# A change to a kernel

A Trainium2 kernel in Tile for eight cores. Each change is traced through the code before it is run; then its result is given, and at the end why.

## The kernel

This version passes the check below. Lines that stand in the diff are not repeated here, as marked.

~~~python
import numpy as np
import ml_dtypes
from concourse import mybir
F32 = mybir.dt.float32
BF = mybir.dt.bfloat16
ACT = mybir.ActivationFunctionType
ALU = mybir.AluOpType
GROUPS = [list(range(8))]
def input_shard_spec():
    c = ("core_a", "core_b", "hbm")
    return {
        "x": (None, c, None, None),
        "L0_tok_log_dt": (c,),
        "L0_tok_inv_A_real": (c, None),
        "L0_tok_A_imag": (c, None),
        "L0_tok_B_ri": (c, None, None),
    }
def _rev(v, bits):
    r = 0
    for i in range(bits):
        r |= ((v >> i) & 1) << (bits - 1 - i)
    return r
CONST_COLS = {}
def _consts():
    parts = []
    n = 0
    def put(name, a):
        nonlocal n
        CONST_COLS[name] = (n, n + a.shape[1])
        n += a.shape[1]
        parts.append(a.astype(np.float32))
    eye = np.eye(128)
    put("ident", eye)
    put("avg", np.full((128, 128), 1 / 256))
    cen = np.eye(256) - 1 / 256
    put("cen0", cen[0:128])
    put("cen1", cen[128:256])
    idx = np.arange(128) // 16
    m = (idx[:, None] == idx[None, :]).astype(np.float32)
    put("mask", np.concatenate([m, m], 1))
    pn = np.zeros((256, 256))
    for k in range(8):
        for t in range(2**k):
            pn[2**k - 1 + t, 2**k + _rev(t, k)] = 1
    put("pn0", pn[0:128])
    put("pn1", pn[128:256])
    pl = np.zeros((256, 256))
    for t in range(256):
        pl[t, _rev(t, 8)] = 1
    put("pl0", pl[0:128])
    put("pl1", pl[128:256])
    return np.concatenate(parts, 1).astype(ml_dtypes.bfloat16)
def kernel(tc, ins, outs):
    nc = tc.nc
    V, S, G, T = nc.vector, nc.scalar, nc.gpsimd, nc.tensor
    out = outs[0]
    table = _consts()
    ctab = nc.inline_tensor(table, name="const_table")
    S.add_instruction(mybir.InstLoadActFuncSet(name=nc.get_next_instruction_name(), act_func_set_id=6, ins=[], outs=[]))
    with (
        tc.sbuf_pool(name="sb", bufs=1) as sb,
        tc.psum_pool(name="ps", bufs=1) as pp,
    ):
        uid = [0]
        def sbt(shape, dt=BF, name=None):
            uid[0] += 1
            return sb.tile(shape, dt, name=name or f"t{uid[0]}", tag=name or f"t{uid[0]}")
        def bank(dt=F32, shape=None, tag="a"):
            uid[0] += 1
            return pp.tile(shape or [128, 512], dt, name=f"p{uid[0]}", tag=tag, bufs={"a": 4, "dbl": 1, "acc": 2}[tag])
        x = ins["x"]
        xin = sbt([128, 4, 128], BF, "xin")
        ain = sbt([32, 2, 2, 64], BF, "ain")
        bin_ = sbt([32, 128], BF, "bin")
        dup = lambda a: a.unsqueeze(1).to_broadcast([a.shape[0], 2, 64])
        ldt = sbt([128, 32], BF, "ldt")
        cs = sbt([128, table.shape[1]], BF, "cs")
        ld = nc.sync.dma_start
        ld(out=ain[:, 0], in_=dup(ins["L0_tok_inv_A_real"][:, :]))
# ... lines 80 to 86 stand in the diff
            return cs[:, s + a : (e if b is None else s + b)]
        wq_n = sbt([128, 6, 256], BF, "wq_n")
        ld(out=wq_n[:], in_=ins["L0_attn_qkv_w"][:, :].rearrange("(t p) c -> p t c", p=128))
        e_mask = CONST_COLS["mask"][1]
        ld(out=cs[:, 128:e_mask], in_=ctab[:, 128:e_mask])
        wp_n = sbt([128, 2, 256], BF, "wp_n")
        ld(out=wp_n[:], in_=ins["L0_attn_proj_w"][:, :].rearrange("(t p) c -> p t c", p=128))
        w1_n = sbt([128, 8, 256], BF, "w1_n")
# ... lines 95 to 100 stand in the diff
        ld(out=cs[:, e_mask:], in_=ctab[:, e_mask:])
        fq_n = sbt([128, 2, 256], BF, "fq_n")
        ld(out=fq_n[:], in_=ins["L0_ffn_Wq"][:, :].rearrange("(t p) c -> p t c", p=128))
        lv_n = sbt([128, 2, 256], BF, "lv_n")
# ... lines 105 to 110 stand in the diff
            return t
        lnh = const([128, 1], float(np.log(0.5)))
        U = sbt([128, 3, 8, 32], F32, "U")
        R = sbt([128, 3, 10, 32], F32, "R")
        P = sbt([128, 3, 6, 32], F32, "P")
        for z in (U, R):
            G.memset(z[:, 0:3:2, 0, :], 0.0)
            G.memset(z[:, 1, 0, :], 1.0)
# ... lines 119 to 140 stand in the diff
        wq = sbt([128, 2, 768], BF, "wq")
        wp = sbt([128, 2, 256], BF, "wp")
        wpc = sbt([128, 2, 256], BF, "wpc")
        w1 = sbt([128, 2, 1024], BF, "w1")
        w2 = sbt([128, 8, 256], BF, "w2")
        gc = sbt([128, 2, 257], BF, "gc")
        vw = sbt([128, 2, 256], BF, "vw")
        rp = sbt([128, 2, 256], BF, "rp")
        lvp = sbt([128, 2, 256], BF, "lvp")
        wot = sbt([128, 2, 256], BF, "wot")
        graw = sbt([128, 2, 256], BF, "graw")
        vcol = sbt([128, 20], F32, "vcol")
        vcolb = sbt([128, 12], BF, "vcolb")
        hb = sbt([128, 2], F32, "hb")
        b1col = sbt([128, 8], F32, "b1col")
        col = lambda i, kc: vcol[:, 2 * i + kc : 2 * i + kc + 1]
        def transposes(dst, srcs):
            n = len(srcs)
            pt = bank(BF, [128, 8, 128])
            for i, s_ in enumerate(srcs):
                T.transpose(out=pt[:, i, :], in_=s_, identity=ident)
            evac(dst, pt[:, 0:n, :])
        def prep():
            for kc in range(2):
                transposes(wq[:, kc, :].rearrange("p (a b) -> p a b", a=6), [wq_n[:, i, 128 * kc : 128 * kc + 128] for i in range(6)])
                yield
            pv = bank(BF, [128, 20])
            T.transpose(out=pv[:], in_=vec[:], identity=ident[0:20, 0:20])
            S.copy(vcol[:], pv[:])
            S.copy(vcolb[:], pv[:, 0:12])
            yield
            transposes(wp[:].rearrange("p k (a b) -> p (k a) b", a=2), [wp_n[:, i, 128 * kc : 128 * kc + 128] for kc in range(2) for i in range(2)])
            yield
            pt = bank()
            for kc in range(2):
                for oc in range(2):
                    T.matmul(pt[:, 256 * kc : 256 * kc + 256], lhsT=wp_n[:, oc, 128 * kc : 128 * kc + 128], rhs=C(f"cen{oc}"), start=oc == 0, stop=oc == 1)
            evac(wpc[:].rearrange("p a b -> p (a b)"), pt[:])
            yield
            for kc in range(2):
                transposes(w1[:, kc, :].rearrange("p (a b) -> p a b", a=8), [w1_n[:, i, 128 * kc : 128 * kc + 128] for i in range(8)])
                yield
            for oc in range(2):
                transposes(w2[:, :, 128 * oc : 128 * oc + 128], [w2_n[:, oc, 128 * i : 128 * i + 128] for i in range(8)])
                yield
            pr = bank()
            for e in range(2):
                T.matmul(pr[:, 256 * e : 256 * e + 256], lhsT=rt_n[:, 0, 128 * e : 128 * e + 128], rhs=C("pn0"), start=True, stop=False)
                T.matmul(pr[:, 256 * e : 256 * e + 256], lhsT=rt_n[0:127, 1, 128 * e : 128 * e + 128], rhs=C("pn1")[0:127], start=False, stop=True)
            evac(rp[:].rearrange("p a b -> p (a b)"), pr[:])
            yield
            pr = bank()
            for d in range(2):
                for k in range(2):
                    T.matmul(pr[:, 256 * d : 256 * d + 256], lhsT=lv_n[:, k, 128 * d : 128 * d + 128], rhs=C(f"pl{k}"), start=k == 0, stop=k == 1)
            evac(lvp[:].rearrange("p a b -> p (a b)"), pr[:])
            yield
            transposes(wot[:].rearrange("p d (o b) -> p (d o) b", o=2), [wo_n[:, o, 128 * d : 128 * d + 128] for d in range(2) for o in range(2)])
            yield
            pr = bank()
            for c in range(2):
                for e in range(2):
                    T.matmul(pr[:, 256 * c : 256 * c + 256], lhsT=fq_n[:, e, 128 * c : 128 * c + 128], rhs=rp[:, e, :], start=e == 0, stop=e == 1)
            evac(graw[:].rearrange("p a b -> p (a b)"), pr[:])
            yield
            pr = bank()
            for l in range(2):
                for d in range(2):
                    T.matmul(pr[:, 256 * l : 256 * l + 256], lhsT=lvp[:, d, 128 * l : 128 * l + 128], rhs=wot[:, d, :], start=d == 0, stop=d == 1)
            S.mul(vw[:].rearrange("p a b -> p (a b)"), pr[:], 1 / 256)
            yield
            pr = bank()
            for c in range(2):
# ... lines 214 to 246 stand in the diff
        S.mul(R[:, 1:3, 8, :], pb2[:], 2.0)
        S.mul(R[:, 0, 8, :], pb2[:, 1, :], -2.0)
        S.mul(P[:, 1:3, 0, :], pb2[:], 2.0)
        S.mul(P[:, 0, 0, :], pb2[:, 1, :], -2.0)
        crd = sbt([128, 16, 32], BF, "crd")
        cid = sbt([128, 16, 32], BF, "cid")
        for q, dst in enumerate((crd, cid)):
            pc = bank(BF, [128, 4, 128])
            for t in range(4):
                T.transpose(out=pc[:, t, :], in_=xd[:, t, q].rearrange("p d n -> p (d n)"), identity=ident)
            S.copy(dst[:].rearrange("p c h -> p (c h)"), pc[:].rearrange("p t c -> p (t c)"))
        w = sbt([128, 2, 32], F32, "w")
        V.tensor_mul(w[:], ai[:], hdt[:].unsqueeze(1).to_broadcast([128, 2, 32]))
        wsq = sbt([128, 2, 32], F32, "wsq")
        V.tensor_mul(wsq[:], w[:], w[:])
        ssum = sbt([128, 32], F32, "ssum")
        V.scalar_tensor_tensor(out=ssum[:], in0=wsq[:, 0, :], scalar=1.0, in1=wsq[:, 1, :], op0=ALU.add, op1=ALU.add)
        den = sbt([128, 32], F32, "den")
        V.scalar_tensor_tensor(out=den[:], in0=w[:, 0, :], scalar=2.0, in1=ssum[:], op0=ALU.mult, op1=ALU.add)
        nr = sbt([128, 32], F32, "nr")
        V.tensor_scalar(nr[:], ssum[:], -1.0, 2.0, ALU.mult, ALU.add)
        rec = sbt([128, 32], F32, "rec")
        V.reciprocal(rec[:], den[:])
        def cmul(E, dst, d0, xt, x0, n, yt, y0):
            tmp = sbt([128, 2, n, 32], F32)
            tmp2 = sbt([128, 2, n, 32], F32)
            yr = yt[:, 1:2, y0 : y0 + 1, :].to_broadcast([128, 2, n, 32])
            yi = yt[:, 2:3, y0 : y0 + 1, :].to_broadcast([128, 2, n, 32])
            E.tensor_tensor(tmp[:], xt[:, 1:3, x0 : x0 + n, :], yr, ALU.mult)
            E.tensor_tensor(tmp2[:], xt[:, 0:2, x0 : x0 + n, :], yi, ALU.mult)
            E.tensor_tensor(dst[:, 1:3, d0 : d0 + n, :], tmp[:], tmp2[:], ALU.add)
            if E is V:
# ... lines 279 to 298 stand in the diff
        PR = sbt([128, 4, 32], BF, "PR")
# ... lines 300 to 360 stand in the diff
            sq = sbt([128, 2, 256], BF, f"sq{b}")
            S.activation(sq[:], xc[:], ACT.Square)
            yield
            var = bank(F32, [128, 256])
            for j in range(2):
                T.matmul(var[:], lhsT=C("avg"), rhs=sq[:, j, :], start=j == 0, stop=j == 1)
            lnv = sbt([128, 2, 256], F32, f"lnv{b}")
# ... lines 368 to 400 stand in the diff
                for t in range(2):
# ... lines 402 to 407 stand in the diff
            for hf in range(2):
# ... lines 409 to 426 stand in the diff
            var = bank(F32, [128, 256])
            for j in range(2):
                T.matmul(var[:], lhsT=C("avg"), rhs=sq[:, j, :], start=j == 0, stop=j == 1)
            lnv = sbt([128, 256], F32, f"lnb{b}")
# ... lines 431 to 474 stand in the diff
            V.tensor_scalar(st[:, 1, :], st[:, 0, :], -4.0, 4e-5, ALU.mult, ALU.add)
            G.tensor_tensor(st[:, 2, :], st[:, 1, :], mhalf[:, 0:2], ALU.pow)
            for t in range(2):
                S.activation(th[:, t, :], lg[:, t, 0:256], ACT.Tanh, scale=st[:, 2, t : t + 1])
            V.tensor_scalar(G2[:, :, 1, :], th[:], 1.0, None, ALU.add)
            V.tensor_scalar(G2[:, :, 0, :], th[:], -1.0, 1.0, ALU.mult, ALU.add)
            yield
            prev = G2[:, :, :, 1:2].rearrange("p t s n -> p t (s n)")
            for k in range(1, 8):
                n = 2**k
                nx = sbt([128, 2, 2, n], BF, f"lp{b}{k}")
                V.tensor_tensor(nx[:], prev.unsqueeze(2).to_broadcast([128, 2, 2, n]), G2[:, :, :, n : 2 * n], ALU.mult)
# ... lines 487 to 498 stand in the diff
                for lc in range(2):
                    T.matmul(po[:], lhsT=lpT[:, lc, :], rhs=vw[:, lc, :], start=False, stop=lc == 1)
                ob = sbt([128, 256], BF, f"ob{b}{t}")
                V.tensor_tensor(ob[:], po[:], wob[:], ALU.add)
                every = sbt([128, 8, 256], BF, f"every{b}{t}")
                with tc.collective(replica_groups=GROUPS, shared_outs=[every[:]], sems=1) as cc:
                    (sem,) = cc.sems
                    inc = cc.remote_dma_broadcast_einops(every[:], ob[:], remote_sem=sem, repeat="R p f -> S p R f")
# ... lines 507 to 516 stand in the diff
~~~

## The check

Each version is built for the chip and then run in the instruction-level simulator with its race detector on. The run must end, and the outputs must be finite and agree with the reference within bounds. A version can fail by a data race, a semaphore race, a deadlock, NaN or inf, wrong values, a read of memory that it has not written, or a refusal by the build. The simulator fills memory that was never written with NaN and refuses most reads of bytes that still belong to an earlier tile. Tile gives a tile its slot at its first write; tiles of one tag take their slots in the order in which the code first writes them, while other ready work may be reordered; a deadlock over slots is found when the kernel is built.

## Change 1, to the kernel above

~~~diff
--- before.py
+++ after.py
@@ -80,7 +80,7 @@
         nc.scalar.dma_start(out=ain[:, 1], in_=dup(ins["L0_tok_A_imag"][:, :]))
         ld(out=cs[:, 0:128], in_=ctab[:, 0:128])
         nc.scalar.dma_start(out=ldt[:], in_=ins["L0_tok_log_dt"][:].unsqueeze(0).to_broadcast([128, 32]))
-        G.dma_start(out=bin_[:], in_=ins["L0_tok_B_ri"][:, :, :].rearrange("h n r -> h (n r)"))
+        ld(out=bin_[:], in_=ins["L0_tok_B_ri"][:, :, :].rearrange("h n r -> h (n r)"))
         ld(out=xin[:], in_=x[:, :, :, :].rearrange("(t c) h n r -> (c h) t (n r)", t=4))
         def C(name, a=0, b=None):
             s, e = CONST_COLS[name]
@@ -95,6 +95,10 @@
         ld(out=w1_n[:], in_=ins["L0_attn_fc1_w"][:, :].rearrange("(t p) c -> p t c", p=128))
         w2_n = sbt([128, 2, 1024], BF, "w2_n")
         ld(out=w2_n[:], in_=ins["L0_attn_fc2_w"][:, :].rearrange("(t p) c -> p t c", p=128))
+        vec = sbt([20, 128], BF, "vec")
+        for i, nme in enumerate(("norm1_g", "norm1_b", "norm2_g", "norm2_b", "proj_b", "fc2_b")):
+            ld(out=vec[2 * i : 2 * i + 2, :], in_=ins["L0_attn_" + nme][:].rearrange("(a b) -> a b", a=2))
+        ld(out=vec[12:20, :], in_=ins["L0_attn_fc1_b"][:].rearrange("(a b) -> a b", a=8))
         rt_n = sbt([128, 2, 256], BF, "rt_n")
         ld(out=rt_n[:, 0, :], in_=ins["L0_ffn_routers"][0:128, :])
         ld(out=rt_n[0:127, 1, :], in_=ins["L0_ffn_routers"][128:255, :])
@@ -105,6 +109,8 @@
         ld(out=lv_n[:], in_=ins["L0_ffn_leaf_values"][:, :].rearrange("(t p) c -> p t c", p=128))
         wo_n = sbt([128, 2, 256], BF, "wo_n")
         ld(out=wo_n[:], in_=ins["L0_ffn_Wout_w"][:, :].rearrange("(t p) c -> p t c", p=128))
+        wob = sbt([128, 256], BF, "wob")
+        ld(out=wob[:], in_=ins["L0_ffn_Wout_b"][:].unsqueeze(0).to_broadcast([128, 256]))
         def const(shape, v, dt=F32):
             t = sbt(shape, dt)
             G.memset(t[:], v)
@@ -119,22 +125,15 @@
         bd = sbt([32, 2, 2, 64], BF, "bd")
         xd = sbt([128, 4, 2, 2, 64], BF, "xd")
         ri = lambda a: a.rearrange("p (n r) -> p r n", r=2).unsqueeze(2).to_broadcast([a.shape[0], 2, 2, 64])
-        G.tensor_copy(bd[:], ri(bin_[:]))
-        for t in range(4):
-            G.tensor_copy(xd[:, t], ri(xin[:, t, :]))
-        vec = sbt([20, 128], BF, "vec")
-        for i, nme in enumerate(("norm1_g", "norm1_b", "norm2_g", "norm2_b", "proj_b", "fc2_b")):
-            G.dma_start(out=vec[2 * i : 2 * i + 2, :], in_=ins["L0_attn_" + nme][:].rearrange("(a b) -> a b", a=2))
-        G.dma_start(out=vec[12:20, :], in_=ins["L0_attn_fc1_b"][:].rearrange("(a b) -> a b", a=8))
-        wob = sbt([128, 256], BF, "wob")
-        G.dma_start(out=wob[:], in_=ins["L0_ffn_Wout_b"][:].unsqueeze(0).to_broadcast([128, 256]))
         eps5 = const([128, 1], 1e-5)
         eps6 = const([128, 1], 1e-6)
         eps10 = const([128, 1], 1e-10)
+        neg1 = const([128, 1], -1.0)
         mhalf = const([128, 4], -0.5)
+        ones = const([128, 512], 1.0, BF)
         vaug = sbt([128, 2, 2, 2, 256], BF, "vaug")
-        for b in range(2):
-            G.memset(vaug[:, b, :, :, 128:256], 1.0)
+        zp = sbt([128, 1024], BF, "zp")
+        G.memset(zp[:], 0.0)
         ident = C("ident")
         def evac(dst, src):
             S.copy(dst, src)
@@ -214,33 +213,55 @@
                 for e in range(2):
                     T.matmul(pr[:, 256 * c : 256 * c + 256], lhsT=C(f"cen{e}", 128 * c, 128 * c + 128), rhs=graw[:, e, :], start=e == 0, stop=e == 1)
             evac(gc[:, :, 0:256], pr[:].rearrange("p (a b) -> p a b", a=2))
-            G.memset(gc[:, :, 256:257], 1 / 256)
             yield
         prep_it = prep()
         def do_prep(n):
             for _ in range(n):
                 next(prep_it, None)
-        pbc = sbt([128, 2], F32, "pbc")
+        rows = sbt([64, 1024], F32, "rows")
+        rhi = sbt([64, 1024], BF, "rhi")
+        def bias_rows():
+            two = lambda i, kc: vcolb[:, 2 * i + kc : 2 * i + kc + 1].to_broadcast([128, 128])
+            for a in (0, 512):
+                pr = bank()
+                n = 512 if a == 0 else 256
+                for kc in range(2):
+                    T.matmul(pr[:, 0:n], lhsT=two(1, kc), rhs=wq[:, kc, a : a + n], start=kc == 0, stop=kc == 1)
+                if a == 0:
+                    S.activation(rows[:, 0:512], pr[0:64, :], ACT.Identity, bias=one1[0:64])
+                else:
+                    for kc in range(2):
+                        T.matmul(pr[:, 256:512], lhsT=two(4, kc), rhs=C(f"cen{kc}"), start=kc == 0, stop=kc == 1)
+                    S.copy(rows[:, 512:1024], pr[0:64, :])
+            G.tensor_copy(zp[0:1, :], rows[0:1, :])
+            G.tensor_copy(rhi[32:33, :], rows[32:33, :])
+            G.tensor_sub(zp[32:33, :], rows[32:33, :], rhi[32:33, :])
+            G.tensor_add(hb[:], vcol[:, 8:10], vcol[:, 10:12])
+        one1 = const([128, 1], 1.0)
         def bias_cols():
             pr = bank()
             for m in range(8):
                 for kc in range(2):
                     T.matmul(pr[:, m : m + 1], lhsT=w1[:, kc, 128 * m : 128 * m + 128], rhs=vcolb[:, 6 + kc : 7 + kc], start=kc == 0, stop=kc == 1)
-            for j in range(2):
-                for i in range(2):
-                    T.matmul(pr[:, 8 + j : 9 + j], lhsT=C(f"cen{i}", 128 * j, 128 * j + 128), rhs=vcolb[:, 8 + i : 9 + i], start=i == 0, stop=i == 1)
-            V.tensor_add(b1col[:], pr[:, 0:8], vcol[:, 12:20])
-            V.tensor_copy(pbc[:], pr[:, 8:10])
-            V.tensor_add(hb[:], vcol[:, 8:10], vcol[:, 10:12])
-            V.tensor_sub(hb[:], hb[:], pbc[:])
+            S.copy(b1raw[:], pr[:, 0:8])
+            G.tensor_add(b1col[:], b1raw[:], vcol[:, 12:20])
+        b1raw = sbt([128, 8], F32, "b1raw")
+        EN = mybir.EngineType
+        man = tc.manual_schedule(engines={EN.PE, EN.Activation, EN.DVE, EN.Pool})
+        man.__enter__()
+        V.tensor_copy(bd[:], ri(bin_[:]))
+        for t in range(4):
+            G.tensor_copy(xd[:, t], ri(xin[:, t, :]))
+        G.memset(vaug[:, :, :, :, 128:256], 1.0)
+        G.memset(gc[:, :, 256:257], 1 / 256)
         pa = bank(BF, [128, 2, 32])
         for q in range(2):
             T.transpose(out=pa[:, q, :], in_=ain[:, q].rearrange("h d n -> h (d n)"), identity=ident[0:32, 0:32])
         hdt = sbt([128, 32], F32, "hdt")
         ai = sbt([128, 2, 32], F32, "ai")
-        S.activation(hdt[:], ldt[:], ACT.Exp, bias=lnh[:])
         S.activation(ai[:, 0, :], pa[:, 0, :], ACT.Exp)
         S.copy(ai[:, 1, :], pa[:, 1, :])
+        S.activation(hdt[:], ldt[:], ACT.Exp, bias=lnh[:])
         pb2 = bank(BF, [128, 2, 32])
         for q in range(2):
             T.transpose(out=pb2[:, q, :], in_=bd[:, q].rearrange("h d n -> h (d n)"), identity=ident[0:32, 0:32])
@@ -279,20 +300,6 @@
                 E.scalar_tensor_tensor(out=dst[:, 0, d0 : d0 + n, :], in0=tmp[:, 1], scalar=-1.0, in1=tmp2[:, 1], op0=ALU.mult, op1=ALU.subtract)
             else:
                 E.tensor_scalar(dst[:, 0, d0 : d0 + n, :], dst[:, 2, d0 : d0 + n, :], -1.0, None, ALU.mult)
-        with tc.manual_schedule(engines={mybir.EngineType.DVE}):
-            V.tensor_mul(U[:, 1, 1, :], nr[:], rec[:])
-            V.scalar_tensor_tensor(out=U[:, 2, 1, :], in0=w[:, 1, :], scalar=2.0, in1=rec[:], op0=ALU.mult, op1=ALU.mult)
-            V.scalar_tensor_tensor(out=U[:, 0, 1, :], in0=w[:, 1, :], scalar=-2.0, in1=rec[:], op0=ALU.mult, op1=ALU.mult)
-            cmul(V, U, 2, U, 1, 1, U, 1)
-            cmul(V, U, 3, U, 1, 2, U, 2)
-            cmul(G, U, 5, U, 1, 3, U, 4)
-            cmul(V, R, 1, U, 4, 1, U, 4)
-            cmul(V, R, 2, R, 1, 1, R, 1)
-            cmul(V, R, 3, R, 1, 2, R, 2)
-            cmul(V, R, 9, R, 4, 1, R, 4)
-            cmul(V, P, 1, R, 8, 2, R, 9)
-            cmul(V, R, 5, R, 1, 3, R, 4)
-            cmul(V, P, 3, P, 0, 2, P, 2)
         US = sbt([128, 8, 32], BF, "US")
         UT = sbt([128, 8, 32], BF, "UT")
         RR = sbt([128, 2, 8, 32], BF, "RR")
@@ -300,61 +307,91 @@
         PI = sbt([128, 4, 32], BF, "PI")
         pv4 = lambda lo, k: P[lo : lo + 64, k].rearrange("p (a b) h -> p a b h", b=3)[:, :, 0:2, :]
         v4 = lambda t, lo: t[lo : lo + 64].rearrange("p (a b) h -> p a b h", b=2)
+        V.tensor_mul(U[:, 1, 1, :], nr[:], rec[:])
+        V.scalar_tensor_tensor(out=U[:, 2, 1, :], in0=w[:, 1, :], scalar=2.0, in1=rec[:], op0=ALU.mult, op1=ALU.mult)
+        V.scalar_tensor_tensor(out=U[:, 0, 1, :], in0=w[:, 1, :], scalar=-2.0, in1=rec[:], op0=ALU.mult, op1=ALU.mult)
+        cmul(V, U, 2, U, 1, 1, U, 1)
+        cmul(V, U, 3, U, 1, 2, U, 2)
+        cmul(G, U, 5, U, 1, 3, U, 4)
+        cmul(V, R, 1, U, 4, 1, U, 4)
+        cmul(V, R, 2, R, 1, 1, R, 1)
+        cmul(V, R, 3, R, 1, 2, R, 2)
+        cmul(V, R, 9, R, 4, 1, R, 4)
+        cmul(V, R, 5, R, 1, 3, R, 4)
+        cmul(V, P, 1, R, 8, 2, R, 9)
+        cmul(V, P, 3, P, 0, 2, P, 2)
+        do_prep(3)
         S.copy(US[0:64], U[0:64, 1])
+        S.copy(UT[64:128], U[64:128, 1])
         S.copy(US[64:128], U[64:128, 2])
         S.copy(UT[0:64], U[0:64, 0])
-        S.copy(UT[64:128], U[64:128, 1])
+        do_prep(2)
         S.copy(RR[:], R[:, 1:3, 0:8, :])
+        do_prep(2)
         S.copy(v4(PI, 0), pv4(0, 0))
         S.mul(v4(PI, 64), pv4(64, 1), -1.0)
         S.copy(v4(PR, 0), pv4(0, 1))
         S.copy(v4(PR, 64), pv4(64, 0))
+        do_prep(100)
+        bias_rows()
+        bias_cols()
         snd = sbt([128, 8, 2, 2, 32], BF, "snd")
+        def warm(src, n):
+            d = bank(F32, [128, 512], tag="dbl")
+            for _ in range(n):
+                T.matmul(d[:], lhsT=ident, rhs=src, start=True, stop=True)
+        Qs, Q2s, Ws, W2s = [], [], [], []
+        for ch in range(2):
+            Ws.append(sbt([128, 4, 16, 16], BF, f"W{ch}"))
+            W2s.append(sbt([128, 4, 16, 16], BF, f"Wb{ch}"))
+            Qs.append(sbt([128, 8, 8, 16], BF, f"Q{ch}"))
+            Q2s.append(sbt([128, 8, 8, 16], BF, f"Qb{ch}"))
         pks = []
         for ch in range(2):
             hs = slice(16 * ch, 16 * ch + 16)
             full = [128, 8, 8, 16]
             wful = [128, 4, 16, 16]
-            W = sbt([128, 4, 16, 16], BF, f"W{ch}")
-            W2 = sbt([128, 4, 16, 16], BF, f"Wb{ch}")
-            Q = sbt([128, 8, 8, 16], BF, f"Q{ch}")
-            Q2 = sbt([128, 8, 8, 16], BF, f"Qb{ch}")
+            Q, Q2, W, W2 = Qs[ch], Q2s[ch], Ws[ch], W2s[ch]
             G.tensor_tensor(W2[:], cid[:, :, hs].unsqueeze(1).to_broadcast(wful), PI[:, :, hs].unsqueeze(2).to_broadcast(wful), ALU.mult)
-            with tc.manual_schedule(engines={mybir.EngineType.DVE}):
-                V.tensor_tensor(Q[:], US[:, :, hs].unsqueeze(1).to_broadcast(full), RR[:, 0, :, hs].unsqueeze(2).to_broadcast(full), ALU.mult)
-                V.tensor_tensor(Q2[:], UT[:, :, hs].unsqueeze(1).to_broadcast(full), RR[:, 1, :, hs].unsqueeze(2).to_broadcast(full), ALU.mult)
-                V.tensor_tensor(Q[:], Q[:], Q2[:], ALU.add)
-                V.tensor_tensor(W[:], crd[:, :, hs].unsqueeze(1).to_broadcast(wful), PR[:, :, hs].unsqueeze(2).to_broadcast(wful), ALU.mult)
-                V.tensor_tensor(W[:], W[:], W2[:], ALU.add)
+            V.tensor_tensor(Q2[:], UT[:, :, hs].unsqueeze(1).to_broadcast(full), RR[:, 1, :, hs].unsqueeze(2).to_broadcast(full), ALU.mult)
+            V.tensor_tensor(Q[:], US[:, :, hs].unsqueeze(1).to_broadcast(full), RR[:, 0, :, hs].unsqueeze(2).to_broadcast(full), ALU.mult)
+            V.tensor_tensor(Q[:], Q[:], Q2[:], ALU.add)
+            V.tensor_tensor(W[:], crd[:, :, hs].unsqueeze(1).to_broadcast(wful), PR[:, :, hs].unsqueeze(2).to_broadcast(wful), ALU.mult)
+            V.tensor_tensor(W[:], W[:], W2[:], ALU.add)
+            if ch == 0:
+                warm(Q2[:].rearrange("p a b h -> p (a b h)")[:, 0:512], 6)
             Qf = Q[:].rearrange("p a b h -> p (a b) h")
             pk = bank(F32, [128, 2, 2, 8, 16], tag="acc")
             Wg = W[:].rearrange("p (j g) (s b) h -> p g j b s h", g=2, b=2)
             for h in range(16):
                 for g in range(2):
-                    T.matmul(pk[64 * g : 64 * g + 64, :, :, :, h].rearrange("p j b s -> p (j b s)"), lhsT=Qf[:, :, h], rhs=W[:].rearrange("p (j g) (s b) h -> p g j s b h", g=2, b=2)[:, g, :, :, :, h], start=True, stop=True)
+                    T.matmul(pk[64 * g : 64 * g + 64, :, :, :, h].rearrange("p j b s -> p (j b s)"), lhsT=Qf[:, :, h], rhs=Wg[:, g, :, :, :, h], start=True, stop=True)
             pks.append(pk)
         for ch, pk in enumerate(pks):
-            pv = pk[:].rearrange("p j b s h -> p j (b s) h").rearrange("p j (s b) h -> p b s j h", b=2)
+            pv = pk[:].rearrange("p j b s h -> p j (b s) h").rearrange("p j (b s) h -> p b s j h", b=2)
             for b in range(2):
                 dst = snd[:, :, b, :, 16 * ch : 16 * ch + 16]
                 if b:
                     V.tensor_copy(dst, pv[:, b])
                 else:
                     S.copy(dst, pv[:, b])
+        man.__exit__(None, None, None)
         rcv = sbt([128, 8, 128], BF, "rcv")
         with tc.collective(replica_groups=GROUPS, shared_outs=[rcv[:]], sems=1) as cc:
             (sem,) = cc.sems
             inc = cc.remote_dma_broadcast_einops(rcv[:], snd[:].rearrange("p s b j h -> p s (b j h)"), remote_sem=sem, rearrange="R P S F -> S P R F")
             cc.wait_inc(sem, inc, acquire=[rcv[:]])
-        do_prep(100)
-        bias_cols()
-        def batch(b):
+        h2 = sbt([128, 2, 512], BF, "h2")
+        x1 = sbt([128, 2, 512], BF, "x1")
+        at = sbt([128, 2, 512], BF, "at")
+        hT = sbt([128, 2, 512], BF, "hT")
+        def attn(b):
             h0v = lambda j: rcv[:].rearrange("p r (b j h) -> p b j r h", b=2, j=2)[:, b, j]
+            bs = slice(256 * b, 256 * b + 256)
             hn = sbt([128, 2, 256], BF, f"hn{b}")
-            x1 = sbt([128, 2, 256], BF, f"x1{b}")
             qT = sbt([128, 2, 256], BF, f"qT{b}")
             ksb = sbt([128, 2, 256], BF, f"ksb{b}")
-            xc = bank(F32, [128, 2, 256])
+            xc = bank(F32, [128, 2, 256], tag="acc")
             for j in range(2):
                 for i in range(2):
                     T.matmul(xc[:, j, :], lhsT=C(f"cen{i}", 128 * j, 128 * j + 128), rhs=h0v(i), start=i == 0, stop=i == 1)
@@ -368,33 +405,27 @@
             rs = sbt([128, 2, 256], F32, f"rs{b}")
             S.activation(lnv[:, 0, :], var[:], ACT.Ln, bias=eps10[:], scale=1.0 + 1e-5)
             S.activation(rs[:, 0, :], lnv[:, 0, :], ACT.Exp, scale=-0.5)
-            S.activation(lnv[:, 1, :], var[:], ACT.Ln, bias=eps5[:])
             for j in range(2):
                 V.scalar_tensor_tensor(out=hn[:, j, :], in0=xc[:, j, :], scalar=col(0, j), in1=rs[:, 0, :], op0=ALU.mult, op1=ALU.mult)
-            for j in range(2):
-                V.tensor_scalar(hn[:, j, :], hn[:, j, :], col(1, j), None, ALU.add)
-            S.activation(rs[:, 1, :], lnv[:, 1, :], ACT.Exp, scale=-0.5)
-            V.tensor_tensor(x1[:], xc[:], rs[:, 1:2, :].to_broadcast([128, 2, 256]), ALU.mult)
-            for j in range(2):
-                V.tensor_scalar(x1[:, j, :], x1[:, j, :], pbc[:, j : j + 1], None, ALU.add)
             yield
             pkv = bank(F32, [128, 2, 512], tag="dbl")
             for t in range(2):
-                for kc in range(2):
-                    T.matmul(pkv[:, t, :], lhsT=hn[:, kc, 128 * t : 128 * t + 128], rhs=wq[:, kc, 256:768], start=kc == 0, stop=kc == 1)
+                T.matmul(pkv[:, t, :], lhsT=ones[:, 0:128], rhs=zp[:, 256:768], start=True, stop=False)
+            for t in range(2):
+                for kc in range(2):
+                    T.matmul(pkv[:, t, :], lhsT=hn[:, kc, 128 * t : 128 * t + 128], rhs=wq[:, kc, 256:768], start=False, stop=kc == 1)
             ek = sbt([128, 2, 256], BF, f"ek{b}")
-            S.activation(ek[:], pkv[:, :, 0:256], ACT.Exp)
-            V.tensor_scalar(ek[:], ek[:], 1.0, None, ALU.min)
-            V.scalar_tensor_tensor(out=ksb[:], in0=pkv[:, :, 0:256], scalar=0.0, in1=ek[:], op0=ALU.max, op1=ALU.add)
+            S.activation(ek[:], pkv[:, :, 0:256], ACT.Exp, bias=neg1[:])
+            V.scalar_tensor_tensor(out=ksb[:], in0=ek[:], scalar=1.0, in1=pkv[:, :, 0:256], op0=ALU.min, op1=ALU.max)
             S.copy(vaug[:, b, :, :, 0:128], pkv[:, :, 256:512].rearrange("p t (a c) -> p t a c", a=2))
             pq = bank(F32, [128, 2, 256])
             for oc in range(2):
-                for kc in range(2):
-                    T.matmul(pq[:, oc, :], lhsT=wq[:, kc, 128 * oc : 128 * oc + 128], rhs=hn[:, kc, :], start=kc == 0, stop=kc == 1)
+                T.matmul(pq[:, oc, :], lhsT=zp[:, 128 * oc : 128 * oc + 128], rhs=ones[:, 0:256], start=True, stop=False)
+                for kc in range(2):
+                    T.matmul(pq[:, oc, :], lhsT=wq[:, kc, 128 * oc : 128 * oc + 128], rhs=hn[:, kc, :], start=False, stop=kc == 1)
             eq = sbt([128, 2, 256], BF, f"eq{b}")
-            S.activation(eq[:], pq[:], ACT.Exp)
-            V.tensor_scalar(eq[:], eq[:], 1.0, None, ALU.min)
-            V.scalar_tensor_tensor(out=qT[:], in0=pq[:], scalar=0.0, in1=eq[:], op0=ALU.max, op1=ALU.add)
+            S.activation(eq[:], pq[:], ACT.Exp, bias=neg1[:])
+            V.scalar_tensor_tensor(out=qT[:], in0=eq[:], scalar=1.0, in1=pq[:], op0=ALU.min, op1=ALU.max)
             yield
             pkv = bank(F32, [128, 2, 256])
             for hf in range(2):
@@ -402,6 +433,8 @@
                     T.matmul(pkv[:, hf, :], lhsT=ksb[:, t, 128 * hf : 128 * hf + 128], rhs=vaug[:, b, t, hf, :], start=t == 0, stop=t == 1)
             kvm = sbt([128, 2, 256], BF, f"kvm{b}")
             V.tensor_tensor(kvm[:], pkv[:], C("mask").unsqueeze(1).to_broadcast([128, 2, 256]), ALU.mult)
+            S.activation(lnv[:, 1, :], var[:], ACT.Ln, bias=eps5[:])
+            S.activation(rs[:, 1, :], lnv[:, 1, :], ACT.Exp, scale=-0.5)
             yield
             num = bank(F32, [128, 2, 256])
             dn = bank(F32, [128, 2, 256])
@@ -409,18 +442,20 @@
                 T.matmul(dn[:, hf, :], lhsT=kvm[:, hf, 128:256], rhs=qT[:, hf, :], start=True, stop=True)
             for hf in range(2):
                 T.matmul(num[:, hf, :], lhsT=kvm[:, hf, 0:128], rhs=qT[:, hf, :], start=True, stop=True)
+            V.tensor_tensor(x1[:, :, bs], xc[:], rs[:, 1:2, :].to_broadcast([128, 2, 256]), ALU.mult)
             zl = sbt([128, 2, 256], F32, f"zl{b}")
             zr = sbt([128, 2, 256], F32, f"zr{b}")
             S.activation(zl[:], dn[:], ACT.Ln, bias=eps6[:])
             S.activation(zr[:], zl[:], ACT.Exp, scale=-1.0)
-            at = sbt([128, 2, 256], BF, f"at{b}")
-            V.tensor_tensor(at[:], num[:], zr[:], ALU.mult)
+            V.tensor_tensor(at[:, :, bs], num[:], zr[:], ALU.mult)
             yield
             x2 = bank(F32, [128, 2, 256])
             for o in range(2):
-                T.matmul(x2[:, o, :], lhsT=ident, rhs=x1[:, o, :], start=True, stop=False)
-                for kc in range(2):
-                    T.matmul(x2[:, o, :], lhsT=wpc[:, kc, 128 * o : 128 * o + 128], rhs=at[:, kc, :], start=False, stop=kc == 1)
+                T.matmul(x2[:, o, :], lhsT=zp[:, 768 + 128 * o : 896 + 128 * o], rhs=ones[:, 0:256], start=o == 0, stop=False)
+                T.matmul(x2[:, o, :], lhsT=ident, rhs=x1[:, o, bs], start=False, stop=False)
+            for o in range(2):
+                for kc in range(2):
+                    T.matmul(x2[:, o, :], lhsT=wpc[:, kc, 128 * o : 128 * o + 128], rhs=at[:, kc, bs], start=False, stop=kc == 1 and o == 1)
             sq = sbt([128, 2, 256], BF, f"sqb{b}")
             S.activation(sq[:], x2[:], ACT.Square)
             yield
@@ -431,44 +466,47 @@
             rs = sbt([128, 256], F32, f"rsb{b}")
             S.activation(lnv[:], var[:], ACT.Ln, bias=eps5[:])
             S.activation(rs[:], lnv[:], ACT.Exp, scale=-0.5)
-            h2 = sbt([128, 2, 256], BF, f"h2{b}")
             for j in range(2):
-                V.scalar_tensor_tensor(out=h2[:, j, :], in0=x2[:, j, :], scalar=col(2, j), in1=rs[:], op0=ALU.mult, op1=ALU.mult)
-            yield "gelu"
-            ha = bank(F32, [128, 2, 256], tag="acc")
-            hT = sbt([128, 2, 256], BF, f"hT{b}")
-            gt = sbt([128, 8, 256], BF, f"gt{b}")
+                V.scalar_tensor_tensor(out=h2[:, j, bs], in0=x2[:, j, :], scalar=col(2, j), in1=rs[:], op0=ALU.mult, op1=ALU.mult)
+            yield
+        def mlp():
+            ha = [bank(F32, [128, 512], tag="acc") for _ in range(2)]
+            gt = sbt([128, 8, 512], BF, "gt")
             for o in range(2):
-                T.matmul(ha[:, o, :], lhsT=ident, rhs=h0v(o), start=o == 0, stop=False)
-                T.matmul(ha[:, o, :], lhsT=ident, rhs=x1[:, o, :], start=False, stop=False)
-                for kc in range(2):
-                    T.matmul(ha[:, o, :], lhsT=wp[:, kc, 128 * o : 128 * o + 128], rhs=at[:, kc, :], start=False, stop=False)
-            for m in range(0, 8, 2):
-                pf = bank(F32, [128, 2, 256])
-                for i in range(2):
-                    for kc in range(2):
-                        T.matmul(pf[:, i, :], lhsT=w1[:, kc, 128 * (m + i) : 128 * (m + i) + 128], rhs=h2[:, kc, :], start=kc == 0, stop=kc == 1)
-                for i in range(2):
-                    S.activation(gt[:, m + i, :], pf[:, i, :], ACT.Gelu, bias=b1col[:, m + i : m + i + 1])
-            yield
+                T.matmul(ha[o][:], lhsT=ident, rhs=x1[:, o, :], start=True, stop=False)
+                for b in range(2):
+                    T.matmul(ha[o][:, 256 * b : 256 * b + 256], lhsT=ident, rhs=rcv[:].rearrange("p r (b j h) -> p b j r h", b=2, j=2)[:, b, o], start=False, stop=False)
+                for kc in range(2):
+                    T.matmul(ha[o][:], lhsT=wp[:, kc, 128 * o : 128 * o + 128], rhs=at[:, kc, :], start=False, stop=False)
+            def fc2(m):
+                for o in range(2):
+                    T.matmul(ha[o][:], lhsT=w2[:, m, 128 * o : 128 * o + 128], rhs=gt[:, m, :], start=False, stop=m == 7)
             for m in range(8):
-                for o in range(2):
-                    T.matmul(ha[:, o, :], lhsT=w2[:, m, 128 * o : 128 * o + 128], rhs=gt[:, m, :], start=False, stop=m == 7 and o == 1)
-            for o in range(2):
-                V.tensor_scalar(hT[:, o, :], ha[:, o, :], hb[:, o : o + 1], None, ALU.add)
+                pf = bank(F32, [128, 512])
+                for kc in range(2):
+                    T.matmul(pf[:], lhsT=w1[:, kc, 128 * m : 128 * m + 128], rhs=h2[:, kc, :], start=kc == 0, stop=kc == 1)
+                S.activation(gt[:, m, :], pf[:], ACT.Gelu, bias=b1col[:, m : m + 1])
+                if m >= 3:
+                    fc2(m - 3)
+            for m in range(5, 8):
+                fc2(m)
+            S.activation(hT[:, 0, :], ha[0][:], ACT.Identity, bias=hb[:, 0:1])
+            V.tensor_scalar(hT[:, 1, :], ha[1][:], hb[:, 1:2], None, ALU.add)
+        def ffn(b):
+            bs = slice(256 * b, 256 * b + 256)
             sq3 = sbt([128, 2, 256], BF, f"sq3{b}")
-            V.tensor_tensor(sq3[:], hT[:], hT[:], ALU.mult)
-            yield
+            V.tensor_tensor(sq3[:], hT[:, :, bs], hT[:, :, bs], ALU.mult)
             G2 = sbt([128, 2, 2, 256], BF, f"G2{b}")
             th = sbt([128, 2, 256], F32, f"th{b}")
             st = sbt([128, 4, 2], F32, f"st{b}")
             lg = bank(F32, [128, 2, 512], tag="dbl")
             for t in range(2):
-                ts_ = slice(128 * t, 128 * t + 128)
-                for j in range(2):
-                    T.matmul(lg[:, t, 258:259], lhsT=sq3[:, j, ts_], rhs=gc[:, j, 256:257], start=j == 0, stop=j == 1)
+                ts_ = slice(256 * b + 128 * t, 256 * b + 128 * t + 128)
                 for j in range(2):
                     T.matmul(lg[:, t, 0:257], lhsT=hT[:, j, ts_], rhs=gc[:, j, :], start=j == 0, stop=j == 1)
+            for t in range(2):
+                for j in range(2):
+                    T.matmul(lg[:, t, 258:259], lhsT=sq3[:, j, 128 * t : 128 * t + 128], rhs=gc[:, j, 256:257], start=j == 0, stop=j == 1)
             V.tensor_copy(st[:, 3, :], lg[:, :, 256])
             V.tensor_tensor(st[:, 0, :], st[:, 3, :], st[:, 3, :], ALU.mult)
             V.tensor_tensor(st[:, 0, :], st[:, 0, :], lg[:, :, 258], ALU.subtract)
@@ -487,12 +525,12 @@
                 prev = nx[:].rearrange("p t s n -> p t (s n)")
             yield
             for t in range(2):
-                ts_ = slice(128 * t, 128 * t + 128)
+                ts_ = slice(256 * b + 128 * t, 256 * b + 128 * t + 128)
                 pt = bank(BF, [128, 2, 128])
                 for lc in range(2):
                     T.transpose(out=pt[:, lc, :], in_=prev[:, t, 128 * lc : 128 * lc + 128], identity=ident)
                 lpT = sbt([128, 2, 128], BF, f"lpT{b}{t}")
-                V.tensor_copy(lpT[:], pt[:])
+                S.copy(lpT[:], pt[:])
                 po = bank(F32, [128, 256])
                 for j in range(2):
                     T.matmul(po[:, 128 * j : 128 * j + 128], lhsT=hT[:, j, ts_], rhs=ident, start=j == 0, stop=False)
@@ -507,10 +545,13 @@
                     cc.wait_inc(sem, inc, acquire=[every[:]])
                 nc.sync.dma_start(out=out[:, :, :].rearrange("(r b) (t p) l -> b t p r l", b=2, t=2)[b, t], in_=every[:])
                 yield
-        g0, g1 = batch(0), batch(1)
-        with tc.manual_schedule(engines={mybir.EngineType.Activation}):
+        def lockstep(g0, g1):
             live = True
             while live:
                 a = next(g0, "end")
                 c = next(g1, "end")
                 live = not (a == "end" and c == "end")
+        with tc.manual_schedule(engines={EN.Activation}):
+            lockstep(attn(0), attn(1))
+            mlp()
+            lockstep(ffn(0), ffn(1))
~~~

### Trace

1. The hunks, in order.
 - Loads: `bin_` moves to `ld`; `vec` (7 DMAs) and `wob` move from `G.dma_start` to `ld`, earlier in the code.
 - Constants: `neg1`, `ones` [128,512], `zp` [128,1024], `one1`; the `vaug` and `gc` column memsets move.
 - `bias_rows` is new (`rows`, `rhi`, `zp`, `hb`); `bias_cols` uses `b1raw`; `pbc` goes.
 - `man` fixes the order on PE, Activation, DVE and Pool from `bd` to the `snd` copies; `prep` is interleaved; `warm` uses tag "dbl"; the `pk` layout changes.
 - `batch` becomes `attn`, `mlp`, `ffn`; `xc` and `ha` use "acc"; `x1, at, h2, hT` become [128,2,512]; biases enter by matmul; `lpT` moves to ACT.

2. Loads. Does a queue change lose a cast? The Trainium skill's DMA page allows a cast only from GpSimd. The moved destinations are BF. The kept loads on sync and scalar (`xin`, `ldt`, `wq_n`) also fill BF tiles without a cast, so those inputs are bf16. The dtypes of `L0_tok_B_ri`, the norm vectors and `Wout_b` are not printed; nothing separates them from the other inputs, but this stays a small residual. The `vec` rows are 0-11 from six pairs and 12-19 from `fc1_b`: all 20 are written before `T.transpose(out=pv[:], in_=vec[:], ...)`.

3. Memsets. `vaug[:, :, :, :, 128:256]` covers both b. The later copy fills `0:128`, so every column read by the kv matmul is written. `gc[:, :, 256:257]` is disjoint from the evacuation to `0:256`. `ones` and `zp` are wholly set by Pool.

4. `bias_rows`. It runs after `do_prep(100)`, so `wq`, `vcol` and `vcolb` exist. `two(1, kc)` takes columns 2 and 3, norm1_b; `two(4, kc)` takes 8 and 9, proj_b; `vcolb` has 12.
 - a=0: `pr[:,0:512]` is the q and k bias; ACT adds `one1`.
 - a=512: columns 0:256 hold the v bias. The second group then starts in the same bank. Its `start` clears bits but not data, and the first group is finished, so no partial sum is lost.
 - `rows` has columns q+1, k+1, v, centred proj_b. All 64 rows are equal because lhsT is a broadcast column.

5. Is `zp` the bias? Partition 0 holds the bf16 rounding of `rows`; partition 32 holds `rows[32] - rhi[32]`, the remainder. The other 126 rows are zero. A contraction with `ones` therefore gives the bias nearly in fp32. Pool touches only SBUF here, and each operand triple starts on the same partition. `rhi` is read only at 32:33, where it was written.

6. Does the algebra hold? Beta has left `hn`; wq^T·beta returns through `zp[:,256:768]` for k and v, and through `zp[:,128*oc...]` for q. With p=x+1, `ACT.Exp` with `neg1` gives exp(x), and `max(min(exp(x),1), x+1)` is x+1 for x>0 and exp(x) for x≤0. That equals the old max(x,0)+min(exp(x),1). `x1` no longer carries the centred proj_b: `x2` gets it from `zp[:,768+128*o:896+128*o]`, and `hb` drops the subtraction. The sum in `ha` is unchanged.

7. Accumulation flags.
 - `pkv` "dbl": t=0 and t=1 lie in separate banks; `start=True` for each, then four adding matmuls.
 - `pq`: oc=0 completes before oc=1 starts in the shared bank.
 - `x2`: o=0 `zp` starts and clears the bank; o=1 `zp` has start False, finds clear bits and overwrites; the rest add. No second start destroys an open group.
 - `ha[o]`: one bank each, start on 512 columns of `x1`, the rest add. `fc2` gets m-3 = 0..4 in the loop, then 5, 6, 7; stop at 7.
 - `lg`: `0:257` is finished before the group at 258 starts; data stays.

8. The `pk` layout. `Wg` is (j,b,s) and the output merges (j b s) with strides 256, 128, 16, which is step 16 and count 32. The reader splits `(b s)` with b=2 and orders b, s, j, h. `snd[:, :, b, :, hs]` is s, j, h: [128,8,2,16] on both sides. The former form wrote (s b) and split (s b); the two changes match.

9. Recurrences, in the new order. U index 4 comes from `cmul(V,U,3,...)` with n=2 before R 1. R 4 comes before R 9 and R 5; R 8 comes from ACT; R 9 comes before P 1; P 1..2 come before P 3. `US`, `UT`, `RR`, `PR`, `PI` are all copied after their sources in code order, and both partition halves of each are written.

10. Can the fixed order block over slots inside `man`? All four engines follow one code order, and each tile's readers come before the slot's next user in it. "a" goes pa, pb2, pc, pc, then prep banks, then those of `bias_rows` and `bias_cols`, each evacuated by ACT within its step. "acc" holds pk0 and pk1. `warm` writes `d`, which nobody reads; its source `Q2` of chunk 0 was written earlier and is not rewritten. The next "dbl" tile is `pkv` of attn(0), after d's six matmuls. No cycle appears.

11. Slots in `attn`. `var` now lives until the Ln after `kvm`. "a" in order: var0, var1, pq0, pq1, pkv0, pkv1. Should pkv0 need var0's slot, could the Ln wait on pkv0? ACT order places that Ln right after the eq and vaug work, and its inputs are only `var` and `eps5`; it does not need `kvm`. So the slot is freed. Next come dn0, num0, dn1, num1, freed by zl and `at`; then x2_0, x2_1 and two var tiles: four live at most.

12. "acc": xc0 and xc1 follow the pk tiles, whose readers are the `snd` copies. They last until `x1`, which precedes `mlp`; then ha0 and ha1. "dbl": pkv0 is read out within its stage before pkv1; likewise lg0 through `th` before lg1.

13. Bank conflicts: ACT's `vaug` copy and DVE's `ksb` read share `pkv` banks. The same tile is tracked by bank and such engine pairs are serialized. The same covers the ACT and DVE reads of `pk`.

14. Joined tiles: `bs` is 0:256 and 256:512. `mlp` reads the whole of `x1, at, h2` after both generators end. `ffn` reads `hT` at `256*b+128*t`, while `sq3` is local and indexed `128*t`. Both halves of `hT` are written, by ACT and by DVE. `lpT` on ACT reads bf16 PSUM, which is legal.

15. SBUF growth is about 9 KiB of `rows`, `rhi`, `zp` and `ones` beside tiles of 4 KiB or less; no shortage is in sight.

16. No fault was found. The riskiest new access is the `x2` accumulation with a single start for two halves; it is closed by `start=o==0`, since the start precedes all else in that bank. Next is the longer life of `var`, closed by the Ln depending only on `var`. The forecast is that the version passes, with the unseen input dtypes and builder limits as the remaining doubt.

Verdict before the run: it passes the check (chance of passing: 83 in 100).

### Result

The version passed the check.

## Why change 1 passed

A near version read memory that it had not written, or went out of bounds:

~~~text
concourse.bass_interp.WorkerFailure: Worker process crashed during simulation: 1 (exit code 1), 2 (exit code 1), 3 (exit code 1), 4 (exit code 1), 5 (exit code 1), 6 (exit code 1), 7 (exit code 1), 8 (exit code 1)
Worker 1 raised RuntimeError: Attempt to read data for sbuf tensor zp_165 (id: 34) accessed memory that's partially uninitialized
(The other workers' errors are in this exception's `raised`, and on stderr.)
~~~

From that version to this one:

~~~diff
--- before.py
+++ after.py
@@ -134,4 +134,5 @@
         vaug = sbt([128, 2, 2, 2, 256], BF, "vaug")
         zp = sbt([128, 1024], BF, "zp")
+        G.memset(zp[:], 0.0)
         ident = C("ident")
         def evac(dst, src):
~~~

The bias now reaches the PE through `zp`, a [128,1024] tile of which `bias_rows` writes only two partitions: `G.tensor_copy(zp[0:1, :], rows[0:1, :])` and `G.tensor_sub(zp[32:33, :], rows[32:33, :], rhi[32:33, :])`. The matmuls read all 128, for example `rhs=zp[:, 256:768]` against `ones[:, 0:128]` and `lhsT=zp[:, 128 * oc : 128 * oc + 128]` against `ones[:, 0:256]`. The contraction sums over partitions, so the other 126 rows must be written, and must be zero for the sum to be the rounded bias plus its remainder.

`G.memset(zp[:], 0.0)` does both. It stands before the two row writes in the code, on the same engine, and Tile orders overlapping writes, so the rows survive it.

The near version differs only by that line. Its eight workers crashed, and the one error printed, worker 1's, says "sbuf tensor zp_165 ... partially uninitialized": two rows written, the rest not. The rule is the check's own: memory never written is filled with NaN, and a version can fail by a read of it. The message names the tensor, not the reading instruction; a matmul on `zp` is the likely reader, since the printed code reads `zp` nowhere else.

The biases, the single start in `x2`, and the matching change of the `pk` layout were also exercised by the passing run.

The trace in hindsight. The forecast was right. Steps 3 and 5 decided it: "`ones` and `zp` are wholly set by Pool" and "The other 126 rows are zero". Step 16 nevertheless named `x2` as the riskiest access, not `zp`.

Step 15 is false in part: "about 9 KiB of `rows`, `rhi`, `zp` and `ones`". Per partition these are 4096, 2048, 2048 and 1024 bytes, 9216 in all, which is right, but "beside tiles of 4 KiB or less" is not: `gt` is [128,8,512] BF, 8192 bytes.

Step 6's "The sum in `ha` is unchanged" holds only with `hb` added: `ha` itself loses the centred proj_b that `x1` carried, and `hb` no longer subtracts it.

Step 2 left the dtypes of the moved loads open. The pass settles those loads and the slot order for the build and simulator; a chip was not run.

To carry over. When a change feeds a matmul from a tile of which only some partitions carry data, and the contraction covers the others too, check that those are written, for instance with zeros over the whole range before the data rows are filled.
